# Moving the first group norm's statistics and first group sum for the next image to later steps of the software-pipelined attention body

A Trainium2 kernel in raw Bass, reviewed for correctness before it was run.

## The reference

~~~python
import numpy as np
import jax
import jax.numpy as jnp
def _softmax(x, axis=-1):
    return jax.nn.softmax(x, axis=axis)
def _gelu(x):
    return jax.nn.gelu(x, approximate=True)
def _silu(x):
    return jax.nn.silu(x)
def _sigmoid(x):
    return jax.nn.sigmoid(x)
def _layernorm(x, axis=-1, eps=1e-05):
    m = jnp.mean(x, axis=axis, keepdims=True)
    v = jnp.var(x, axis=axis, keepdims=True)
    return (x - m) / jnp.sqrt(v + eps)
def _scatter_add(tgt, idx, src, axis=0):
    return tgt.at[idx].add(src)
def _segment_sum(src, seg, n):
    return jax.ops.segment_sum(src, seg, n)
kernel_name = 'mk_conv_preact_d2_conv_nchw384_r2_e16f35'
def setup_inputs(seed: int=0):
    np.random.seed(seed)
    _w = jnp.asarray
    def _rec_inputs():
        import jax
        import jax.numpy as jnp
        _gk = jax.random.key(seed)
        x = -0.0001476 + 0.9999 * jax.random.normal(jax.random.fold_in(_gk, 1), (32, 192, 56, 56), jnp.float32)
        return x
    x = _rec_inputs()
    def _L0_conv_setup():
        import jax, jax.numpy as jnp
        import numpy as np
        WS, NH = (7, 12)
        DIM, B, H, W = (192, 32, 56, 56)
        def _rel_index(ws):
            coords = np.stack(np.meshgrid(np.arange(ws), np.arange(ws), indexing='ij')).reshape(2, -1)
            rel = (coords[:, :, None] - coords[:, None, :]).transpose(1, 2, 0)
            rel[..., 0] += ws - 1
            rel[..., 1] += ws - 1
            rel[..., 0] *= 2 * ws - 1
            return jnp.asarray(rel.sum(-1), dtype=jnp.int32)
        key = jax.random.key(seed)
        k1, k2, k3, k4, k5 = jax.random.split(key, 5)
        x = jax.random.normal(k1, (B, DIM, H, W), dtype=jnp.float32)
        w_qkv = jax.random.normal(k2, (3 * DIM, DIM), dtype=jnp.float32) * DIM ** (-0.5)
        w_proj = jax.random.normal(k3, (DIM, DIM), dtype=jnp.float32) * DIM ** (-0.5)
        b_proj = jax.random.normal(k4, (DIM,), dtype=jnp.float32) * 0.02
        bias_table = jax.random.normal(k5, ((2 * WS - 1) ** 2, NH), dtype=jnp.float32) * 0.02
        rel_index = _rel_index(WS)
        return {'x': x, 'w_qkv': w_qkv, 'w_proj': w_proj, 'b_proj': b_proj, 'bias_table': bias_table, 'rel_index': rel_index}
    _L0_conv_all = _L0_conv_setup()
    _L0_conv_in = {k: v for k, v in _L0_conv_all.items() if k in ('w_qkv', 'w_proj', 'b_proj', 'bias_table', 'rel_index')}
    del _L0_conv_all
    def _L1_conv_setup():
        import jax, jax.numpy as jnp
        from jax import lax
        import numpy as np
        H, W = (32, 32)
        K = 5
        SIGMA = 0.5
        CHAN_PER_POS = 8
        INIT_STRIDE = 16
        BATCH = 32
        def _num_offsets(h, w, s):
            ny = (h - s) // s * 2 + 1
            nx = (w - s) // s * 2 + 1
            return (ny, nx, ny * nx - 1)
        def _displace(x, off_int):
            _, _, _, h, w = x.shape
            def shift_one(xp, dxy):
                dx, dy = (dxy[0], dxy[1])
                ys = jnp.arange(h) - dy
                xs = jnp.arange(w) - dx
                ym = (ys >= 0) & (ys < h)
                xm = (xs >= 0) & (xs < w)
                ysc = jnp.clip(ys, 0, h - 1)
                xsc = jnp.clip(xs, 0, w - 1)
                out = xp[:, :, ysc][:, :, :, xsc]
                return out * (ym[:, None] & xm[None, :]).astype(xp.dtype)
            return jax.vmap(shift_one, in_axes=(1, 0), out_axes=1)(x, off_int)
        key = jax.random.key(seed)
        k1, k2 = jax.random.split(key)
        ny, nx, npos = _num_offsets(H, W, INIT_STRIDE)
        C = npos * CHAN_PER_POS
        x = jax.random.normal(k1, (BATCH, C, H, W), dtype=jnp.float32)
        offs = []
        for ih in range(-(ny // 2), ny // 2 + 1):
            for iw in range(-(nx // 2), nx // 2 + 1):
                if ih == 0 and iw == 0:
                    continue
                offs.append([iw * INIT_STRIDE, ih * INIT_STRIDE])
        offset = jnp.asarray(np.array(offs, dtype=np.float32))
        offset = offset + jax.random.uniform(k2, offset.shape, dtype=jnp.float32, minval=-0.4, maxval=0.4)
        return {'x': x, 'offset': offset}
    _L1_conv_all = _L1_conv_setup()
    _L1_conv_in = {k: v for k, v in _L1_conv_all.items() if k in ('offset',)}
    del _L1_conv_all
    return {'x': x, 'L0_conv_w_qkv': _L0_conv_in['w_qkv'], 'L0_conv_w_proj': _L0_conv_in['w_proj'], 'L0_conv_b_proj': _L0_conv_in['b_proj'], 'L0_conv_bias_table': _L0_conv_in['bias_table'], 'L0_conv_rel_index': _L0_conv_in['rel_index'], 'L1_conv_offset': _L1_conv_in['offset']}
def reference(x, L0_conv_w_qkv, L0_conv_w_proj, L0_conv_b_proj, L0_conv_bias_table, L0_conv_rel_index, L1_conv_offset):
    import jax
    import jax.numpy as jnp
    def _L0_conv_ref(x, w_qkv, w_proj, b_proj, bias_table, rel_index):
        import jax, jax.numpy as jnp
        import numpy as np
        WS, NH = (7, 12)
        DIM, B, H, W = (192, 32, 56, 56)
        def _rel_index(ws):
            coords = np.stack(np.meshgrid(np.arange(ws), np.arange(ws), indexing='ij')).reshape(2, -1)
            rel = (coords[:, :, None] - coords[:, None, :]).transpose(1, 2, 0)
            rel[..., 0] += ws - 1
            rel[..., 1] += ws - 1
            rel[..., 0] *= 2 * ws - 1
            return jnp.asarray(rel.sum(-1), dtype=jnp.int32)
        b, c, h, w = x.shape
        hd = c // NH
        scale = hd ** (-0.5)
        hh, ww = (h // WS, w // WS)
        qkv = jnp.einsum('bchw,oc->bohw', x, w_qkv)
        qkv = qkv.reshape(b, 3, NH, hd, hh, WS, ww, WS)
        qkv = qkv.transpose(1, 0, 4, 6, 2, 5, 7, 3).reshape(3, b * hh * ww, NH, WS * WS, hd)
        q, k, v = (qkv[0], qkv[1], qkv[2])
        bias = bias_table[rel_index].transpose(2, 0, 1)
        dots = jnp.einsum('wnid,wnjd->wnij', q, k) * scale + bias[None]
        attn = jax.nn.softmax(dots, axis=-1)
        out = jnp.einsum('wnij,wnjd->wnid', attn, v)
        out = out.reshape(b, hh, ww, NH, WS, WS, hd).transpose(0, 3, 6, 1, 4, 2, 5).reshape(b, c, h, w)
        out = jnp.einsum('bchw,oc->bohw', out, w_proj) + b_proj[None, :, None, None]
        return out
    def _L1_conv_ref(x, offset):
        import jax, jax.numpy as jnp
        from jax import lax
        import numpy as np
        H, W = (32, 32)
        K = 5
        SIGMA = 0.5
        CHAN_PER_POS = 8
        INIT_STRIDE = 16
        BATCH = 32
        def _num_offsets(h, w, s):
            ny = (h - s) // s * 2 + 1
            nx = (w - s) // s * 2 + 1
            return (ny, nx, ny * nx - 1)
        def _displace(x, off_int):
            _, _, _, h, w = x.shape
            def shift_one(xp, dxy):
                dx, dy = (dxy[0], dxy[1])
                ys = jnp.arange(h) - dy
                xs = jnp.arange(w) - dx
                ym = (ys >= 0) & (ys < h)
                xm = (xs >= 0) & (xs < w)
                ysc = jnp.clip(ys, 0, h - 1)
                xsc = jnp.clip(xs, 0, w - 1)
                out = xp[:, :, ysc][:, :, :, xsc]
                return out * (ym[:, None] & xm[None, :]).astype(xp.dtype)
            return jax.vmap(shift_one, in_axes=(1, 0), out_axes=1)(x, off_int)
        B, C, h, w = x.shape
        P = offset.shape[0]
        cpp = C // P
        off_round = jnp.round(offset)
        off_int = off_round.astype(jnp.int32)
        disp = _displace(x.reshape(B, P, cpp, h, w), off_int).reshape(B, C, h, w)
        sub = offset - lax.stop_gradient(off_round)
        c = K // 2
        jj, ii = jnp.meshgrid(jnp.arange(K, dtype=jnp.float32) - c, jnp.arange(K, dtype=jnp.float32) - c, indexing='xy')
        field = jnp.stack([jj, ii], axis=-1)
        d = field[None] + sub[:, None, None, :]
        kernel = jnp.exp(-jnp.sum(d * d, axis=-1) / (2.0 * SIGMA ** 2))
        kernel = kernel / jnp.sum(kernel, axis=(1, 2), keepdims=True)
        kw = jnp.repeat(kernel, cpp, axis=0)[:, None]
        out = lax.conv_general_dilated(disp, kw, window_strides=(1, 1), padding=[(c, c), (c, c)], feature_group_count=C, dimension_numbers=('NCHW', 'OIHW', 'NCHW'))
        return out
    def _gn(v, G=32, eps=1e-05):
        B_, C_, H_, W_ = v.shape
        g = v.reshape(B_, G, C_ // G, H_, W_)
        m = jnp.mean(g, axis=(2, 3, 4), keepdims=True)
        s = jnp.var(g, axis=(2, 3, 4), keepdims=True)
        return ((g - m) / jnp.sqrt(s + eps)).reshape(v.shape)
    def _ln_c(v, eps=1e-06):
        m = jnp.mean(v, axis=1, keepdims=True)
        s = jnp.var(v, axis=1, keepdims=True)
        return (v - m) / jnp.sqrt(s + eps)
    def _ln_t(v, eps=1e-05):
        m = jnp.mean(v, axis=-1, keepdims=True)
        s = jnp.var(v, axis=-1, keepdims=True)
        return (v - m) / jnp.sqrt(s + eps)
    def _to_tokens(v):
        B_, C_, H_, W_ = v.shape
        return v.reshape(B_, C_, H_ * W_).transpose(0, 2, 1)
    def _from_tokens(t, like):
        B_, C_, H_, W_ = like.shape
        return t.transpose(0, 2, 1).reshape(B_, C_, H_, W_)
    x = x + _L0_conv_ref(_gn(x), L0_conv_w_qkv, L0_conv_w_proj, L0_conv_b_proj, L0_conv_bias_table, L0_conv_rel_index)
    x = x + _L1_conv_ref(_gn(x), L1_conv_offset)
    return x
_drawn_inputs = setup_inputs
def setup_inputs(seed=0):
    import zlib
    import numpy as np
    out = dict(_drawn_inputs(seed))
    spreads = {}
    factors = {'L0_conv_bias_table': 8.0}
    for name, (base, spread) in spreads.items():
        noise = np.random.default_rng([zlib.crc32(name.encode()), seed]).standard_normal(out[name].shape)
        drawn = base * np.exp(spread * noise) if base else spread * noise
        out[name] = jnp.asarray(drawn.astype(out[name].dtype))
    for name, factor in factors.items():
        out[name] = (out[name] * factor).astype(out[name].dtype)
    return out
~~~

## The kernel before

This version passed the check below.

Parts that the change does not touch are left out, as marked.

~~~python
from contextlib import ExitStack
import numpy as np
import concourse.bass as bass
from concourse import mybir
F32 = mybir.dt.float32
F16 = mybir.dt.float16
I32 = mybir.dt.int32
ALU = mybir.AluOpType
ACT = mybir.ActivationFunctionType
AX = mybir.AxisListType
C, HW = 192, 56
CM, CT = 128, 64
WS, NH, HD = 7, 12, 16
NT = WS * WS
NWX = HW // WS
ROW = NWX * NT
TOK = HW * HW
CHUNK = 2 * ROW
NCH = TOK // CHUNK
PAIRS = NWX * NWX // 2
PPC = PAIRS // NCH
PPR = NWX // 2
NHP = NH // 2
DH = 4
DC = DH * NT
QPAD = 16
POS, CPP = 8, C // 8
CC = C // 2
BC = 6
NB = CC // BC
SY = 2 * HW
WSC = 256.0
PSC = 1024.0
ASC = 64.0
GROUPS = 32
CPG = C // GROUPS
EPS = 1e-5
TAPS, SIGMA = 5, 0.5
ROUND = 1.5 * 2.0 ** 23
FAR = 2.0 ** 20
NREL = (2 * WS - 1) ** 2
LATE_TAIL = 3
EARLY = 6
CF = {}
# ... lines 45 to 50 left out
NCF = _at
KEEP = CF["u0"][0]
def constants():
# ... lines 54 to 70 left out
    put("taps", np.tile(np.arange(TAPS) - TAPS // 2, (128, 1)))
# ... lines 72 to 84 left out
SET_HOT, SET_GAUSS, SET_ALL = 5, 23, 42
def build(nc, x, w_in, b_out, table, rel, offset, cf, ch, scratch, out):
    images = x.shape[0]
    ctx = ExitStack()
    with ctx:
        def sb(name, shape, dt):
            return ctx.enter_context(nc.sbuf_tensor(name, shape, dt))
        def pb(name, shape):
            return ctx.enter_context(nc.psum_tensor(name, shape, F32))
        def sem(name):
            return ctx.enter_context(nc.semaphore(name))
# ... lines 96 to 128 left out
        gst = [sb(f"gst{n}", [128, 12, 6], F32) for n in (1, 2)]
        gmv = [sb(f"gmv{n}", [128, 2, 2], F32) for n in (1, 2)]
        gmean = [sb(f"gmean{n}", [128, 2], F32) for n in (1, 2)]
        gd = [sb(f"gd{n}", [128, 2], F32) for n in (1, 2)]
        gv = [sb(f"gv{n}", [128, 2], F32) for n in (1, 2)]
        gve = [sb(f"gve{n}", [128, 2], F32) for n in (1, 2)]
        grs = [sb(f"grs{n}", [128, 2], F32) for n in (1, 2)]
# ... lines 136 to 147 left out
        pO = pb("pO", [128, 2, 2, 128])
        pV = pb("pV", [128, 512])
        pQ = pb("pQ", [128, 512])
        pM = pb("pM", [128, 512])
        S = {n: sem(n) for n in (
            "const_in", "setup", "setup_act", "setup_pe",
            "x_in", "x1_out", "xr_in", "y_out", "stack_q", "stack_k", "stack_t", "vst0", "vst1",
            "gn1_bn", "gn2_bn", "gn1_dve", "gn1_pe", "gn1_pool", "gn2_dve", "gn2_pe", "gn2_pool",
            "xnh_a", "xnl_p", "xtl_d",
            "qk_pe", "qk_act", "qk_dve", "v_pe", "v_act", "v_dve",
# ... lines 158 to 161 left out
        PER = {"x_in": 64, "x1_out": 128, "xr_in": 64, "y_out": 8 * 16, "stack_q": 192 * NCH,
               "stack_k": 192 * NCH, "stack_t": 192 * NCH, "gn1_bn": 12, "gn2_bn": 12, "gn1_dve": 8, "gn1_pe": 2, "gn1_pool": 2,
               "gn2_dve": 13, "gn2_pe": 3, "gn2_pool": 1, "xnh_a": 16, "xnl_p": 8,
               "xtl_d": 8, "qk_pe": 24, "qk_act": 24, "qk_dve": 24, "pj_pe": 16, "pj_act": 16,
# ... lines 166 to 346 left out
        def _(pe):
# ... lines 348 to 360 left out
            pe.wait_ge(S["setup"], SET_ALL)
            def group_sum(n, o, src):
                for col, (a, b) in enumerate((("gmm", "gtm"), ("gmt", "gtt"))):
                    pe.matmul(o[:, col:col + 1], const(a), src[:, 0:1], start=True, stop=False,
# ... lines 365 to 380 left out
            def values(i, step):
# ... lines 382 to 388 left out
                for k in (0, 1):
                    at = 2 * NT * ((2 * step + k) % (2 * PPC))
                    t, o = slice(at, at + 2 * NT), pV[0:2 * NT, C * k:C * k + C]
                    three(o, xnh[:, t], xnl[:, t], wmh[:, w], wml[:, w], stop=False)
                    pe.matmul(o, xnt[:, t], wth[:, w], start=False, stop=False, skip_group_check=True)
# ... lines 394 to 407 left out
                    for win in (0, 1):
                        half = slice(64 * win, 64 * win + 64)
                        pe.matmul(pS[half, bank, 0:NT * (h1 - h0)], addb[:, half], biasT[:, NT * h0:NT * h1],
                                  start=True, stop=False, skip_group_check=True)
                    for win in (0, 1):
                        t = NT * (2 * q + win)
                        for hp in range(h0 // 2, h1 // 2):
                            at = NT * (2 * hp - h0)
                            o = pS[64 * win:64 * win + 64, bank, at:at + 2 * NT]
                            mm = pe.matmul(o.rearrange("p (a j) -> p a j", a=2),
                                           qst[:, c % 2, CHUNK * hp + t:CHUNK * hp + t + 64],
                                           kst[:, c % 2, hp, :, t:t + NT], start=False, stop=True,
                                           skip_group_check=True)
                mm.then_inc(S["s_pe"], 1)
            def turn(i, p):
                pe.wait_ge(S["norm_p"], nth("norm_p", i, p + 1))
                if due("t_dve", i, p):
                    pe.wait_ge(S["t_dve"], nth("t_dve", i, p))
                for hp in range(NHP):
                    mm = pe.transpose(pT_[0:98, 128 * hp:128 * hp + 128],
                                      probn[:, p % 2, 98 * hp:98 * hp + 98], const("ident"))
                mm.then_inc(S["t_pe"], 1)
            def attend(i, p):
                pe.wait_ge(S["t_dve"], nth("t_dve", i, p + 1))
                g = p // PPR
                pe.wait_ge(S[f"vst{g % 2}"], nth(f"vst{g % 2}", i, 64 * (g // 2 + 1)))
                if p % 2 == 0:
                    if due("o_dve", i, p // 2):
                        pe.wait_ge(S["o_dve"], nth("o_dve", i, p // 2))
                for win in (0, 1):
                    for hps in (range(4), range(4, NHP)):
                        for k, (a, b) in enumerate(((0, 0), (1, 0), (0, 1))):
                            for hp in hps:
                                r = 32 * (hp % 4)
                                mm = pe.matmul(pO[r:r + 32, p % 2, hp // 4, NT * win:NT * win + NT],
                                               vv[:, g % 2, win, p % PPR, a, hp::NHP],
                                               pT[0:98, p % 2, b, 2 * hp + win, :],
                                               start=(k == 0), stop=(k == 2), skip_group_check=True)
                mm.then_inc(S["o_pe"], 1)
            def project(i, r, tail):
                if due("pj_act", i, 2 * r):
                    pe.wait_ge(S["pj_act"], nth("pj_act", i, 2 * r))
                pe.wait_ge(S["o_dve"], nth("o_dve", i, 2 * r + 2))
                at = 3 * C + CT * tail
                w, o = slice(at, at + CM), (tail_bank(r) if tail else pV)[:, 0:ROW]
                three(o, wmh[:, w], wml[:, w], om[:, r % 2, 0, :], om[:, r % 2, 1, :], stop=False)
                pe.matmul(o, wth[:, w], ot[:, r % 2, :], start=False, stop=False, skip_group_check=True)
                pe.matmul(o, wtl[:, w], ot[:, r % 2, :], start=False, stop=True,
                          skip_group_check=True).then_inc(S["pj_pe"], 1)
            def blur(i, b, stage):
                if stage == 0:
                    pe.wait_ge(S["xcl_p"], nth("xcl_p", i, b + 1))
                    if b == 0:
                        pe.wait_ge(S["gn2_dve"], nth("gn2_dve", i, 13))
                    else:
                        pe.wait_ge(S["y_dve"], nth("y_dve", i, b))
                    src = xc
                else:
                    pe.wait_ge(S["z_dve"], nth("z_dve", i, b + 1))
                    src = z
                m = 2 * (b // (CPP // 2 // BC)) + (1 if stage == 0 else 0)
                for j in range(BC // 2):
                    k = slice(SY * j, SY * j + SY)
                    mm = three(pM[0:SY, k], src[:, b % 2, 0, k], src[:, b % 2, 1, k],
                               amat[:, 0, m, :], amat[:, 1, m, :])
                mm.then_inc(S["c1_pe" if stage == 0 else "c2_pe"], 1)
            def body(i, prev, att, nxt):
                for p in range(PAIRS):
                    was = before(proj_step, p, prev, att, nxt)
                    if p >= 2 and att or p < 2 and prev:
                        attend(i if p >= 2 else i - 1, (p - 2) % PAIRS)
                    b = blur_step(p, 12, prev)
                    if b is not None:
                        blur(i - 1, b, 0)
                    if p >= 1 and att or p < 1 and prev:
                        turn(i if p >= 1 else i - 1, (p - 1) % PAIRS)
                    if nxt and p in (13, 17):
                        pe.wait_ge(S["gn1_dve"], nth("gn1_dve", i + 1, 3 if p == 13 else 7))
                    v = v_step(p, att, nxt)
                    for n, row, tail in was:
                        if v and not tail:
                            pe.wait_ge(S["pj_act"], nth("pj_act", i + n, 2 * row + 1))
                    if v:
                        values(i + v[0], v[1])
                    if att if p < PAIRS - 1 else nxt:
                        scores(i + (p + 1) // PAIRS, (p + 1) % PAIRS)
                    u = before(v_step, p, prev, att, nxt)
                    for n, row, tail in proj_step(p, prev, att):
                        if not tail and u:
                            pe.wait_ge(S["v_dve"], nth("v_dve", i + u[0], u[1] + 1))
                        w, c = divmod(p // PPC + 1, NCH)
                        if tail and row < NWX - 1 and (nxt if w else att):
                            pe.wait_ge(S["qk_dve"], nth("qk_dve", i + w, 6 * c + 6))
                        if tail and row == NWX - 1 and due("y_dve", i - 1, 0):
                            pe.wait_ge(S["y_dve"], nth("y_dve", i - 1, 0))
                        project(i + n, row, tail)
                    q = qk_step(p, att, nxt)
                    for n, row, tail in was:
                        if q and tail and row < NWX - 1:
                            pe.wait_ge(S["pj_act"], nth("pj_act", i + n, 2 * row + 2))
                    if q:
                        qk(i + q[0], q[1], q[2])
                    if b is not None:
                        blur(i - 1, b, 1)
                    if nxt and p in (12, 16):
                        if u:
                            pe.wait_ge(S["v_dve"], nth("v_dve", i + u[0], u[1] + 1))
                        pe.wait_ge(S["gn1_dve"], nth("gn1_dve", i + 1, 2 if p == 12 else 6))
                        group_sum(1, pV, gmv[0][:, :, 0] if p == 12 else gv[0]).then_inc(S["gn1_pe"], 1)
                    if prev and p == 5:
                        pe.wait_ge(S["pj_act"], nth("pj_act", i - 1, 16))
                        pe.wait_ge(S["gn2_dve"], nth("gn2_dve", i - 1, 2))
                        group_sum(2, pM, gmv[1][:, :, 0]).then_inc(S["gn2_pe"], 1)
                    if prev and p == 6:
                        pe.wait_ge(S["gn2_dve"], nth("gn2_dve", i - 1, 6))
                        group_sum(2, pM, gv[1]).then_inc(S["gn2_pe"], 1)
                    if prev and p == 9:
                        pe.wait_ge(S["gn2_dve"], nth("gn2_dve", i - 1, 12))
                        o = pM[0:SY, 0:2 * CC].rearrange("p (a c) -> p a c", a=2)
                        pe.matmul(o[:, :, 0:CM // 2], const("lm"), cmain, start=True, stop=True,
                                  skip_group_check=True)
                        pe.matmul(o[:, :, CM // 2:CC], const("lm", CT), ctail, start=True, stop=True,
                                  skip_group_check=True).then_inc(S["gn2_pe"], 1)
            bodies(pe, body)
        @block.scalar
        def _(act):
            act.wait_ge(S["setup"], SET_GAUSS)
            act.activation(gauss, gauss, ACT.Exp, scale=-1.0 / (2 * SIGMA ** 2)).then_inc(S["setup_act"], 1)
            act.activation(tapv, tapv, ACT.Exp, scale=-1.0 / (2 * SIGMA ** 2)).then_inc(S["setup_act"], 1)
            act.wait_ge(S["setup"], SET_ALL)
            def norm(i, c, s):
                row, tail = 2 * c + s % 2, s // 2
                act.wait_ge(S["gn1_pool"], nth("gn1_pool", i, 2))
                done = PPC // 2 * (c - 1) - (0 if s % 2 else 2)
                if due("v_pe", i, done):
                    act.wait_ge(S["v_pe"], nth("v_pe", i, done))
                if due("qk_pe", i, 6 * (c - 1)):
                    act.wait_ge(S["qk_pe"], nth("qk_pe", i, 6 * (c - 1)))
                if tail:
                    act.wait_ge(S["xnl_p"], nth("xnl_p", i, 2 * c + s - 1))
                elif due("xtl_d", i, 2 * c + s - 1):
                    act.wait_ge(S["xtl_d"], nth("xtl_d", i, 2 * c + s - 1))
                t = slice(ROW * (row % 4), ROW * (row % 4) + ROW)
                if tail:
                    h, u = 64 * (row // 4), slice(ROW * (row % 4), ROW * (row % 4) + ROW)
                    src, g = windows(xt[h:h + 64, par(i), u]), slice(h, h + 64)
                    hi, full = xnt[0:64, t], xnf[0:64, s % 2, :]
                else:
                    src, g = windows(xm[:, par(i), ROW * row:ROW * row + ROW]), slice(0, 128)
                    hi, full = xnh[:, t], xnf[:, s % 2, :]
                for o in (full, hi):
                    a = act.activation(wmajor(o), src, ACT.Identity, bias=gbias[g, tail:tail + 1],
                                       scale=grs[0][g, tail:tail + 1])
                a.then_inc(S["xnh_a"], 1)
            def qk_hi(i, c, g):
                act.wait_ge(S["qk_pe"], nth("qk_pe", i, 6 * c + g + 1))
                if g == 0 and due("stack_q", i, 192 * c):
                    act.wait_ge(S["stack_q"], nth("stack_q", i, 192 * c))
                if g == 2 and due("stack_k", i, 192 * c):
                    act.wait_ge(S["stack_k"], nth("stack_k", i, 192 * c))
                if g == 4 and due("stack_t", i, 192 * c):
                    act.wait_ge(S["stack_t"], nth("stack_t", i, 192 * c))
                blk, t = g // 2, slice(ROW * (g % 2), ROW * (g % 2) + ROW)
                qs = -HD ** -0.5 / WSC
                if blk == 0:
                    act.activation(qks[:, 0, t], pQ[:, 0:ROW], ACT.Copy, scale=qs).then_inc(S["qk_act"], 1)
                elif blk == 1:
                    act.activation(qks[:, 2, t], pQ[:, 0:ROW], ACT.Copy, scale=const("kmask")[:, 0:1])
                    act.activation(qks[:, 3, t], pQ[:, 0:ROW], ACT.Copy,
                                   scale=const("kmask")[:, 1:2]).then_inc(S["qk_act"], 1)
                else:
                    act.activation(mix[:, 0, t], pQ[:, 0:ROW], ACT.Copy, scale=const("tscale"))
                    act.activation(mix[64:128, 1, t], pQ[64:128, 0:ROW], ACT.Copy,
                                   scale=const("kmask")[64:128, 1:2]).then_inc(S["qk_act"], 1)
            def v_hi(i, step):
                act.wait_ge(S["v_pe"], nth("v_pe", i, step + 1))
                g = step // 2
                if due(f"vst{g % 2}", i, 64 * (g // 2)):
                    act.wait_ge(S[f"vst{g % 2}"], nth(f"vst{g % 2}", i, 64 * (g // 2)))
                act.activation(v_out(step, 0), pairs2(pV[0:98, 0:2 * C]), ACT.Copy,
                               scale=1.0 / WSC).then_inc(S["v_act"], 1)
            def direct(i, p):
                act.wait_ge(S["max_d"], nth("max_d", i, 2 * p + 1))
                if due("norm_p", i, p - 1):
                    act.wait_ge(S["norm_p"], nth("norm_p", i, p - 1))
# ... lines 593 to 615 left out
            def project_out(i, r, tail):
# ... lines 617 to 623 left out
                else:
                    act.activation(pjt[:, 0, :], pV[:, 0:ROW], ACT.Identity, bias=bp[:, 0:1],
                                   scale=1.0 / WSC).then_inc(S["pj_act"], 1)
            def body(i, prev, att, nxt):
# ... lines 628 to 662 left out
        def _(dve):
# ... lines 664 to 736 left out
                    return dve.scalar_tensor_tensor(out=o, in0=ps[rows], scalar=scale, in1=hi,
                                                    op0=ALU.mult, op1=ALU.subtract)
                a, k = slice(0, 128), const("kmask")
                if blk == 0:
                    last = low(qks[:, 1, t], qks[:, 0, t], a, qs)
                elif blk == 1:
                    for odd in (0, 1):
                        last = low(qks[:, 4 + odd, t], qks[:, 2 + odd, t], a, k[:, odd:odd + 1])
                else:
                    low(mix[:, 2, t], mix[:, 0, t], a, const("tscale"))
                    a = slice(64, 128)
                    last = low(mix[a, 3, t], mix[a, 1, t], a, k[a, 1:2])
                last.then_inc(S["qk_dve"], 1)
            def v_lo(i, step):
                dve.wait_ge(S["v_act"], nth("v_act", i, step + 1))
                dve.scalar_tensor_tensor(out=v_out(step, 1), in0=pairs2(pV[0:98, 0:2 * C]), scalar=1.0 / WSC,
                                         in1=v_out(step, 0), op0=ALU.mult,
                                         op1=ALU.subtract).then_inc(S["v_dve"], 1)
            def maximum(i, p):
                dve.wait_ge(S["s_pe"], nth("s_pe", i, p + 1))
                dve.tensor_reduce(mx[:, p % 2, 0:DH], heads(pS[:, 0, 0:DC]), AX.X, ALU.min).then_inc(S["max_d"], 1)
                dve.tensor_reduce(mx[:, p % 2, DH:NH], heads(pS[:, 1, 0:NH * NT - DC]), AX.X,
                                  ALU.min).then_inc(S["max_d"], 1)
            def subtract(i, p):
                dve.wait_ge(S["max_d"], nth("max_d", i, 2 * p + 2))
                if due("norm_p", i, p - 1):
                    dve.wait_ge(S["norm_p"], nth("norm_p", i, p - 1))
                dve.tensor_tensor(heads(prob[:, p % 2, DC:]), heads(pS[:, 1, 0:NH * NT - DC]),
                                  spread(mx[:, p % 2, DH:NH], NT), ALU.subtract).then_inc(S["sub_d"], 1)
            def denominators(i, p):
                dve.wait_ge(S["exp_a"], nth("exp_a", i, p + 1))
                dve.tensor_reduce(den[:, p % 2, DH:NH], heads(prob[:, p % 2, DC:]), AX.X,
                                  ALU.add).then_inc(S["sum_d"], 1)
            def inverse(i, p):
                dve.wait_ge(S["sum_d"], nth("sum_d", i, p + 1))
                dve.reciprocal(den[:, p % 2, :], den[:, p % 2, :]).then_inc(S["rden_d"], 1)
            def turned_lo(i, p):
                dve.wait_ge(S["t_act"], nth("t_act", i, p + 1))
                dve.scalar_tensor_tensor(out=pT[0:98, p % 2, 1], in0=turned(), scalar=PSC,
                                         in1=pT[0:98, p % 2, 0], op0=ALU.mult,
                                         op1=ALU.subtract).then_inc(S["t_dve"], 1)
            def out_lo(i, k):
                dve.wait_ge(S["o_act"], nth("o_act", i, k + 1))
                r, t = k // 2, slice(196 * (k % 2), 196 * (k % 2) + 196)
                dve.scalar_tensor_tensor(out=pairs2(om[:, r % 2, 1, t]), in0=pO[:, :, 0, 0:98], scalar=1.0 / PSC,
                                         in1=pairs2(om[:, r % 2, 0, t]), op0=ALU.mult, op1=ALU.subtract)
                dve.scalar_tensor_tensor(out=pairs2(ot[64:128, r % 2, t]), in0=pO[0:64, :, 1, 0:98],
                                         scalar=1.0 / PSC, in1=pairs2(ot[0:64, r % 2, t]), op0=ALU.mult,
                                         op1=ALU.subtract).then_inc(S["o_dve"], 1)
            def aggregate(n, i):
                name = f"gn{n + 1}_dve"
                dve.bn_aggr(gmv[n][:, 0, :], gst[n][:, 0:8, :]).then_inc(S[name], 1)
                dve.bn_aggr(gmv[n][:, 1, :], gst[n][:, 8:12, :]).then_inc(S[name], 1)
            def center(n, i, ps):
                name = f"gn{n + 1}_dve"
                dve.wait_ge(S[f"gn{n + 1}_pe"], nth(f"gn{n + 1}_pe", i, 1))
                dve.tensor_copy(gmean[n][:, :], ps[:, 0:2]).then_inc(S[name], 1)
                dve.wait_ge(S[name], nth(name, i, 3))
                dve.tensor_tensor(gd[n][:, :], gmv[n][:, :, 0], gmean[n][:, :], ALU.subtract).then_inc(S[name], 1)
                dve.wait_ge(S[name], nth(name, i, 4))
                dve.tensor_tensor(gd[n][:, :], gd[n][:, :], gd[n][:, :], ALU.mult).then_inc(S[name], 1)
                dve.wait_ge(S[name], nth(name, i, 5))
                dve.tensor_tensor(gv[n][:, :], gd[n][:, :], gmv[n][:, :, 1], ALU.add).then_inc(S[name], 1)
            def add_eps(n, i, ps):
                dve.wait_ge(S[f"gn{n + 1}_pe"], nth(f"gn{n + 1}_pe", i, 2))
                dve.tensor_scalar(gve[n][:, :], ps[:, 0:2], EPS, None, ALU.add).then_inc(S[f"gn{n + 1}_dve"], 1)
            def body(i, prev, att, nxt):
                for p in range(PAIRS):
                    rows = [(n, r) for n, on in ((0, att), (-1, prev)) for r in range(NWX)
                            if on and p == PPR * r + 8 + n * PAIRS]
                    for n, r in rows:
                        dve.wait_ge(S["x1_p"], nth("x1_p", i + n, 2 * r + 1))
                    if prev and p == 4:
                        dve.wait_ge(S["x1_p"], nth("x1_p", i - 1, 16))
                    if prev and p == 5:
                        dve.wait_ge(S["gn2_bn"], nth("gn2_bn", i - 1, 12))
                    if nxt and p == 8:
                        dve.wait_ge(S["x_in"], nth("x_in", i + 1, 64))
                    if nxt and p == 12:
                        dve.wait_ge(S["gn1_bn"], nth("gn1_bn", i + 1, 12))
                    if p >= 2 and att or p < 2 and prev:
                        turned_lo(i if p >= 2 else i - 1, (p - 2) % PAIRS)
                    if prev and p == 5:
                        aggregate(1, i - 1)
                    if nxt and p == 12:
                        aggregate(0, i + 1)
                    b = blur_step(p, 13, prev)
                    if b is not None:
                        dve.wait_ge(S["c2_pe"], nth("c2_pe", i - 1, b + 1))
                        y = xr[:, BC * HW * b:BC * HW * (b + 1)]
                        dve.scalar_tensor_tensor(out=y, in0=pM[0:SY, 0:3 * SY], scalar=1.0 / ASC, in1=y,
                                                 op0=ALU.mult, op1=ALU.add).then_inc(S["y_dve"], 1)
                    if att:
                        maximum(i, p)
                    if att:
                        subtract(i, p)
                    m = norm_step(p - 1, att, nxt)
                    if m and m[2] >= 2:
                        tail_lo(i + m[0], m[1], m[2])
                    if prev and p == 10:
                        dve.wait_ge(S["gn2_pe"], nth("gn2_pe", i - 1, 3))
                        dve.tensor_copy(coef[:, :, :], pM[0:SY, 0:2 * CC].rearrange("p (a c) -> p a c", a=2)
                                        ).then_inc(S["gn2_dve"], 1)
                    v = before(v_step, p, prev, att, nxt)
                    if v:
                        v_lo(i + v[0], v[1])
                    if nxt and p == 13:
                        center(0, i + 1, pV)
                    if nxt and p == 17:
                        add_eps(0, i + 1, pV)
                        dve.tensor_scalar(gneg[:, :], gmean[0][:, :], -1.0, None, ALU.mult).then_inc(S["gn1_dve"], 1)
                    if prev and p == 7:
                        add_eps(1, i - 1, pM)
                    q = before(qk_step, p, prev, att, nxt)
                    if q:
                        qk_lo(i + q[0], q[1], q[2])
                    if p % 2 and (p >= 3 and att or p < 3 and prev):
                        out_lo(i if p >= 3 else i - 1, ((p - 3) % PAIRS) // 2)
                    if prev and p == 6:
                        center(1, i - 1, pM)
                    if att:
                        denominators(i, p)
                    b = blur_step(p, 12, prev)
                    if b is not None:
                        dve.wait_ge(S["z_act"], nth("z_act", i - 1, b + 1))
                        dve.scalar_tensor_tensor(out=z[:, b % 2, 1, :], in0=pM[0:SY, 0:3 * SY], scalar=1.0 / ASC,
                                                 in1=z[:, b % 2, 0, :], op0=ALU.mult,
                                                 op1=ALU.subtract).then_inc(S["z_dve"], 1)
                    if att:
                        inverse(i, p)
                    for n, r in rows:
                        dve.bn_stats(gst[1][:, r, :], xm[:, par(i + n), ROW * r:ROW * r + ROW]
                                     ).then_inc(S["gn2_bn"], 1)
                    if prev and p == 4:
                        for t in range(4):
                            dve.bn_stats(gst[1][:, 8 + t, :],
                                         xt[:, par(i - 1), ROW * t:ROW * t + ROW]).then_inc(S["gn2_bn"], 1)
                    if nxt and 8 <= p < 12:
                        for r in range(3 * (p - 8), 3 * (p - 8) + 3):
                            src = xm[:, par(i + 1), ROW * r:ROW * r + ROW] if r < 8 else \
                                xt[:, par(i + 1), ROW * (r - 8):ROW * (r - 7)]
                            dve.bn_stats(gst[0][:, r, :], src).then_inc(S["gn1_bn"], 1)
                    if prev and p == 8:
                        dve.wait_ge(S["gn2_pool"], nth("gn2_pool", i - 1, 1))
                        dve.scalar_tensor_tensor(out=gnb[:, :], in0=gmean[1][:, :], scalar=-1.0, in1=grs[1][:, :],
                                                 op0=ALU.mult, op1=ALU.mult).then_inc(S["gn2_dve"], 1)
                        dve.wait_ge(S["gn2_dve"], nth("gn2_dve", i - 1, 8))
                        if due("xcl_p", i - 1, 0):
                            dve.wait_ge(S["xcl_p"], nth("xcl_p", i - 1, 0))
                        for n, g in enumerate((grs[1], gnb)):
                            dve.tensor_scalar(cmain[:, n, :], const("sm"), g[:, 0:1], None,
                                              ALU.mult).then_inc(S["gn2_dve"], 1)
                            dve.tensor_scalar(ctail[:, n, :], const("sm", CT)[:, 0:CT // 2], g[0:64, 1:2], None,
                                              ALU.mult).then_inc(S["gn2_dve"], 1)
            bodies(dve, body)
        @block.gpsimd
        def _(pool):
            pool.wait_ge(S["setup"], SET_ALL)
            def norm_lo(i, c, s):
                row = 2 * c + s
                pool.wait_ge(S["xnh_a"], nth("xnh_a", i, 4 * c + s + 1))
                t = slice(ROW * (row % 4), ROW * (row % 4) + ROW)
                pool.tensor_tensor(xnl[:, t], xnf[:, s, :], xnh[:, t], ALU.subtract).then_inc(S["xnl_p"], 1)
                pool.wait_ge(S["xnl_p"], nth("xnl_p", i, 2 * c + s + 1))
            def add_residual(i, r, tail):
                pool.wait_ge(S["pj_act"], nth("pj_act", i, 2 * r + tail + 1))
                pool.wait_ge(S["xnh_a"], nth("xnh_a", i, 4 * (r // 2) + 4))
                if tail:
                    h, t = 64 * (r // 4), slice(ROW * (r % 4), ROW * (r % 4) + ROW)
                    v, a = windows(xt[h:h + 64, par(i), t]), wmajor(pjt[h:h + 64, 1, :])
                else:
                    v, a = windows(xm[:, par(i), ROW * r:ROW * r + ROW]), wmajor(pjt[:, 0, :])
                pool.tensor_tensor(v, v, a, ALU.add).then_inc(S["x1_p"], 1)
                pool.wait_ge(S["x1_p"], nth("x1_p", i, 2 * r + tail + 1))
            def body(i, prev, att, nxt):
                for p in range(PAIRS):
                    if nxt and p == 18:
                        pool.wait_ge(S["gn1_dve"], nth("gn1_dve", i + 1, 8))
                        if due("xnh_a", i, 16):
                            pool.wait_ge(S["xnh_a"], nth("xnh_a", i, 16))
                        pool.tensor_tensor(grs[0][:, :], gve[0][:, :], mhalf[:, :],
                                           ALU.pow).then_inc(S["gn1_pool"], 1)
                        pool.wait_ge(S["gn1_pool"], nth("gn1_pool", i + 1, 1))
                        pool.tensor_tensor(gbias[:, :], gneg[:, :], grs[0][:, :], ALU.mult).then_inc(S["gn1_pool"], 1)
                        pool.wait_ge(S["gn1_pool"], nth("gn1_pool", i + 1, 2))
                    b = blur_step(p, 11, prev)
                    if b is not None:
                        pool.wait_ge(S["xch_a"], nth("xch_a", i - 1, b + 1))
                        pool.tensor_tensor(xc[:, b % 2, 1, :], xcf[0:SY, b % 2, :], xc[:, b % 2, 0, :],
                                           ALU.subtract).then_inc(S["xcl_p"], 1)
                        pool.wait_ge(S["xcl_p"], nth("xcl_p", i - 1, b + 1))
                    b = blur_step(p, 10, prev)
                    if b is not None:
                        if b == 0:
                            pool.wait_ge(S["xr_in"], nth("xr_in", i - 1, 64))
                            pool.wait_ge(S["gn2_dve"], nth("gn2_dve", i - 1, 13))
                        cols = slice(BC * b, BC * b + BC)
                        v = xcf[0:SY, b % 2, :].rearrange("p (c x) -> p c x", x=HW)
                        src = xr[:, BC * HW * b:BC * HW * (b + 1)].rearrange("p (c x) -> p c x", x=HW)
                        pool.tensor_tensor(v, src, spread(coef[:, 0, cols], HW), ALU.mult).then_inc(S["xcm_p"], 1)
                        pool.wait_ge(S["xcm_p"], nth("xcm_p", i - 1, b + 1))
                        pool.tensor_tensor(v, v, spread(coef[:, 1, cols], HW), ALU.add).then_inc(S["xcf_p"], 1)
                        pool.wait_ge(S["xcf_p"], nth("xcf_p", i - 1, b + 1))
                    n = norm_step(p - 1, att, nxt)
                    if n and n[2] < 2:
                        norm_lo(i + n[0], n[1], n[2])
                    for n, row, tail in before(proj_step, p, prev, att, nxt):
                        add_residual(i + n, row, tail)
                    if prev and p == 8:
                        pool.wait_ge(S["gn2_dve"], nth("gn2_dve", i - 1, 7))
                        pool.tensor_tensor(grs[1][:, :], gve[1][:, :], mhalf[:, :],
                                           ALU.pow).then_inc(S["gn2_pool"], 1)
                        pool.wait_ge(S["gn2_pool"], nth("gn2_pool", i - 1, 1))
                    if att:
                        pool.wait_ge(S["rden_d"], nth("rden_d", i, p + 1))
# ... lines 952 to 957 left out
def kernel(x, L0_conv_w_qkv, L0_conv_w_proj, L0_conv_b_proj, L0_conv_bias_table, L0_conv_rel_index,
# ... lines 959 to 971 left out
    aps = [nc.dram_tensor(n, a.shape, mybir.dt.from_np(a.dtype), kind="ExternalInput").ap()
           for n, a in arrays.items()]
    scratch = nc.dram_tensor("x1_scratch", (C, TOK), F32, kind="Internal").ap()
    out = nc.dram_tensor("out_0", x.shape, F32, kind="ExternalOutput").ap()
# ... lines 976 to 979 left out
~~~

## The change

While image i runs attention, the body also prepares the first group norm of image i+1. The change starts that work two steps later: `bn_stats` on steps 10 to 13 instead of 8 to 11, the aggregation and mean group sum on step 14, and the centering on step 15. The variance sum stays on step 16 and `add_eps` on step 17, so the chain becomes back to back. The later `x_in` wait gives the load of the next image more time, and the small sums still borrow the bank `pV`.

~~~diff
--- before.py
+++ after.py
@@ -480,10 +480,10 @@
                     if b is not None:
                         blur(i - 1, b, 0)
                     if p >= 1 and att or p < 1 and prev:
                         turn(i if p >= 1 else i - 1, (p - 1) % PAIRS)
-                    if nxt and p in (13, 17):
-                        pe.wait_ge(S["gn1_dve"], nth("gn1_dve", i + 1, 3 if p == 13 else 7))
+                    if nxt and p in (15, 17):
+                        pe.wait_ge(S["gn1_dve"], nth("gn1_dve", i + 1, 3 if p == 15 else 7))
                     v = v_step(p, att, nxt)
                     for n, row, tail in was:
                         if v and not tail:
                             pe.wait_ge(S["pj_act"], nth("pj_act", i + n, 2 * row + 1))
@@ -508,13 +508,13 @@
                     if q:
                         qk(i + q[0], q[1], q[2])
                     if b is not None:
                         blur(i - 1, b, 1)
-                    if nxt and p in (12, 16):
+                    if nxt and p in (14, 16):
                         if u:
                             pe.wait_ge(S["v_dve"], nth("v_dve", i + u[0], u[1] + 1))
-                        pe.wait_ge(S["gn1_dve"], nth("gn1_dve", i + 1, 2 if p == 12 else 6))
-                        group_sum(1, pV, gmv[0][:, :, 0] if p == 12 else gv[0]).then_inc(S["gn1_pe"], 1)
+                        pe.wait_ge(S["gn1_dve"], nth("gn1_dve", i + 1, 2 if p == 14 else 6))
+                        group_sum(1, pV, gmv[0][:, :, 0] if p == 14 else gv[0]).then_inc(S["gn1_pe"], 1)
                     if prev and p == 5:
                         pe.wait_ge(S["pj_act"], nth("pj_act", i - 1, 16))
                         pe.wait_ge(S["gn2_dve"], nth("gn2_dve", i - 1, 2))
                         group_sum(2, pM, gmv[1][:, :, 0]).then_inc(S["gn2_pe"], 1)
@@ -809,17 +809,17 @@
                     if prev and p == 4:
                         dve.wait_ge(S["x1_p"], nth("x1_p", i - 1, 16))
                     if prev and p == 5:
                         dve.wait_ge(S["gn2_bn"], nth("gn2_bn", i - 1, 12))
-                    if nxt and p == 8:
+                    if nxt and p == 10:
                         dve.wait_ge(S["x_in"], nth("x_in", i + 1, 64))
-                    if nxt and p == 12:
+                    if nxt and p == 14:
                         dve.wait_ge(S["gn1_bn"], nth("gn1_bn", i + 1, 12))
                     if p >= 2 and att or p < 2 and prev:
                         turned_lo(i if p >= 2 else i - 1, (p - 2) % PAIRS)
                     if prev and p == 5:
                         aggregate(1, i - 1)
-                    if nxt and p == 12:
+                    if nxt and p == 14:
                         aggregate(0, i + 1)
                     b = blur_step(p, 13, prev)
                     if b is not None:
                         dve.wait_ge(S["c2_pe"], nth("c2_pe", i - 1, b + 1))
@@ -839,9 +839,9 @@
                                         ).then_inc(S["gn2_dve"], 1)
                     v = before(v_step, p, prev, att, nxt)
                     if v:
                         v_lo(i + v[0], v[1])
-                    if nxt and p == 13:
+                    if nxt and p == 15:
                         center(0, i + 1, pV)
                     if nxt and p == 17:
                         add_eps(0, i + 1, pV)
                         dve.tensor_scalar(gneg[:, :], gmean[0][:, :], -1.0, None, ALU.mult).then_inc(S["gn1_dve"], 1)
@@ -870,10 +870,10 @@
                     if prev and p == 4:
                         for t in range(4):
                             dve.bn_stats(gst[1][:, 8 + t, :],
                                          xt[:, par(i - 1), ROW * t:ROW * t + ROW]).then_inc(S["gn2_bn"], 1)
-                    if nxt and 8 <= p < 12:
-                        for r in range(3 * (p - 8), 3 * (p - 8) + 3):
+                    if nxt and 10 <= p < 14:
+                        for r in range(3 * (p - 10), 3 * (p - 10) + 3):
                             src = xm[:, par(i + 1), ROW * r:ROW * r + ROW] if r < 8 else \
                                 xt[:, par(i + 1), ROW * (r - 8):ROW * (r - 7)]
                             dve.bn_stats(gst[0][:, r, :], src).then_inc(S["gn1_bn"], 1)
                     if prev and p == 8:
~~~

## The check

The check is the build for the chip, then a run in the instruction-level simulator with its race detector on. The run must end, and the outputs must be finite and agree with the reference within bounds. The ways it can end:

A. it passes
B. a data race: two accesses to the same memory (SBUF, PSUM or DRAM) that nothing orders, a PSUM bank conflict among them
C. a semaphore race: a wait that different increments can meet, or an increment or clear that is not ordered with a wait and can change what the wait sees
D. deadlock or hang: instructions wait on each other for ever, whether the build finds the cycle, the simulator stops, or the run times out
E. NaN or inf turns up in an output or on the way
F. wrong values: finite, but they differ from the reference by more than the check allows
G. a read of memory that was never written or still holds another tile's data, or an access out of bounds
H. the build refuses the kernel: no space, an operand or instruction that the hardware rules do not allow, or a check of the builder such as low-precision accumulation
I. the chip stops the program with an error

## The review, before the run

The riskiest resource is the PSUM bank `pV`. Three PE producers share it: `values` (read by `v_hi` and `v_lo`), the main `project` (read by ACT in `project_out`), and `group_sum(1, pV, ...)` (read by DVE in `center` and `add_eps`).

**Who owns `pV` at each step.** `v_step` and `proj_step` are not shown, so their phases have to come from the visible waits.
- A main projection waits `v_dve` for `u`, the value step at p-1. `values` waits `pj_act` for a main projection at p-1 (`was`). Neither waits for the other inside one step, so they must occupy opposite parities.
- The old group sums at 12 and 16 also wait on `u`, and the old PE waits at 13 and 17 sit just before `values`. Value steps are therefore odd and main projections even.
- Row r's last `attend` (pair 4r+3) is at step 4r+5, and `out_lo` with k = 2r+1 is also at 4r+5. DVE waits `x1_p` 2r+1 at step 4r+8 (`p == PPR * r + 8`), and Pool adds the residual one step after the projection. An even step between these is 4r+6.
- The alternative, multiples of 4, would have collided with the old sums at 12 and 16, which passed.
- Main projections are therefore at 6, 10, 14, 18 and so on. That also explains why the old code left 14 empty between 13 and 16.

**Step 14 after the change, with `att` and `nxt` true.**
1. PE runs `project(i, 2, 0)`, which writes `pV[:, 0:392]` and raises `pj_pe` to 5 within image i.
2. ACT then reads `pV[:, 0:ROW]` into `pjt[:, 0, :]` and raises `pj_act` to 5.
3. Later in the same PE step, `group_sum(1, pV, gmv[0][:, :, 0] ...)` writes `pV` columns 0 and 1 with `start=True`.

The waits before item 3 are `v_dve` for the values of step 13 and `gn1_dve` 2. The first was already met before the projection. The second comes from `aggregate(0, i + 1)`, which DVE issues near the top of its step 14, with no dependence on ACT's projection read.

Nothing waits for `pj_act` 5. The wait that would do so, `2 * row + 1` through `was`, stands before `values` at step 15, after the group sum. Compare the gn2 sum at step 5, which does wait `pj_act` 16 before taking `pM`.

The PE write and the ACT read of the same bytes are therefore unordered. If the sum lands first, the projection also loses two columns. DVE's `center` can then read `pV` while ACT still reads that bank. The Trainium skill's PSUM page counts any two engines on one bank and quadrant at once as a collision, reads included.

**Checked and safe.**
- `gn1_bn`: steps 10 to 13 still give 12 increments, r = 0..11, and the wait for 12 is at step 14.
- `gn1_dve`: 2 from aggregate, 4 from center, then `gve` and `gneg`, total 8. The PE waits 2, 3, 6, 7 and Pool's 8 still match.
- `gn1_pe`: 2 per image, read in order.
- `x_in`: waited for at step 10, before the first `bn_stats` in the same step.
- Deadlock: PE's wait at 14 needs only DVE's early step 14. DVE's center at 15 needs the PE sum at 14 and scores for pair 15, which PE issues before that sum. PE's wait at 16 needs DVE's step 15. No cycle is visible.
- `values` at 15 waits `gn1_dve` 3, so `center` reads its two columns before they are overwritten.
- The sum at 16 follows the values of 15 through `u`. No main projection is at 16, and `add_eps` at 17 is guarded by `gn1_dve` 7.
- Numerics, shapes and operands of the moved instructions are unchanged.

The prologue body without attention has no projection at 14, so the fault begins with the first body that has both `att` and `nxt`.

Least trust: the group sum on `pV` at step 14, straight after the main projection of row 2.

Chances: A 7%, B 84%, C 1%, D 2%, E 0.5%, F 4%, G 0.5%, H 0.5%, I 0.5%.

Forecast: B.

## The result

The version failed with a data race.

~~~text
PsumBankConflict: PSUM bank conflict (core 0): Activation READ(pV) and the earlier PE WRITE(pV) both use PSUM bank 5, partitions 0-31, and nothing orders them: the earlier instruction is PE instruction #1226 and engine Activation is only synchronized with PE instructions through #1217. Two engines may not access one 2048-byte PSUM bank within the same 32-partition quadrant at the same time, reads included and whether or not their bytes overlap (here partitions 0-127 on PE and 0-127 on Activation): the bank is one single-ported RAM per partition and the hardware does not arbitrate. On trn2 the NEFF runs to completion and NRT reports TRAINIUM_NC_ERROR_TYPE_PSUM_COLLISION (NRT_EXEC_COMPLETED_WITH_ERR, code 1004), a colliding read can return corrupted data and a colliding Activation or DVE write is mostly dropped; measured for every pairing of a PE write, an Activation read or write and a DVE read or write in one block, clean across quadrants and across banks. Order the two with a semaphore wait, or put them on different banks. (neuron-cc's scheduler fences such pairs, in a pass concourse does not run; Tile serializes the accesses to each PSUM bank.)
Prior Instruction I-2421 :  PE Matmult out=[dt.float32@pV_set+1:[[512, 128], [1, 1]]] in=[dt.float32@gmv1_set+2:[[4, 128], [2, 1]], dt.float32@cst_set+512:[[819, 128], [1, 128]]] start_tensor_calc=False stop_tensor_calc=True tile_size=(128, 128) tile_position=(0, 0)  update:S[gn1_pe]++1
Current Instruction I-10800 : ACT Activation wait:S[x1_p]>=3 out=[dt.float32@pjt_set:[[784, 128], [1, 392]]] in=[dt.float32@pV_set:[[512, 128], [1, 392]], dt.float32@bp_set:[[2, 128], [1, 1]], 0.00390625, 0] func=ActivationFunctionType.Identity  update:S[pj_act]++1
~~~

## The repair

A later version passed the same check. Against the failing version:

~~~diff
--- before.py
+++ after.py
@@ -475,20 +475,20 @@
                 for p in range(PAIRS):
                     was = before(proj_step, p, prev, att, nxt)
                     if p >= 2 and att or p < 2 and prev:
                         attend(i if p >= 2 else i - 1, (p - 2) % PAIRS)
                     b = blur_step(p, 12, prev)
                     if b is not None:
                         blur(i - 1, b, 0)
                     if p >= 1 and att or p < 1 and prev:
                         turn(i if p >= 1 else i - 1, (p - 1) % PAIRS)
-                    if nxt and p in (15, 17):
-                        pe.wait_ge(S["gn1_dve"], nth("gn1_dve", i + 1, 3 if p == 15 else 7))
+                    if nxt and p in (13, 17):
+                        pe.wait_ge(S["gn1_dve"], nth("gn1_dve", i + 1, 3 if p == 13 else 7))
                     v = v_step(p, att, nxt)
                     for n, row, tail in was:
                         if v and not tail:
                             pe.wait_ge(S["pj_act"], nth("pj_act", i + n, 2 * row + 1))
                     if v:
                         values(i + v[0], v[1])
                     if att if p < PAIRS - 1 else nxt:
                         scores(i + (p + 1) // PAIRS, (p + 1) % PAIRS)
                     u = before(v_step, p, prev, att, nxt)
@@ -503,23 +503,23 @@
                         project(i + n, row, tail)
                     q = qk_step(p, att, nxt)
                     for n, row, tail in was:
                         if q and tail and row < NWX - 1:
                             pe.wait_ge(S["pj_act"], nth("pj_act", i + n, 2 * row + 2))
                     if q:
                         qk(i + q[0], q[1], q[2])
                     if b is not None:
                         blur(i - 1, b, 1)
-                    if nxt and p in (14, 16):
+                    if nxt and p in (12, 16):
                         if u:
                             pe.wait_ge(S["v_dve"], nth("v_dve", i + u[0], u[1] + 1))
-                        pe.wait_ge(S["gn1_dve"], nth("gn1_dve", i + 1, 2 if p == 14 else 6))
-                        group_sum(1, pV, gmv[0][:, :, 0] if p == 14 else gv[0]).then_inc(S["gn1_pe"], 1)
+                        pe.wait_ge(S["gn1_dve"], nth("gn1_dve", i + 1, 2 if p == 12 else 6))
+                        group_sum(1, pV, gmv[0][:, :, 0] if p == 12 else gv[0]).then_inc(S["gn1_pe"], 1)
                     if prev and p == 5:
                         pe.wait_ge(S["pj_act"], nth("pj_act", i - 1, 16))
                         pe.wait_ge(S["gn2_dve"], nth("gn2_dve", i - 1, 2))
                         group_sum(2, pM, gmv[1][:, :, 0]).then_inc(S["gn2_pe"], 1)
                     if prev and p == 6:
                         pe.wait_ge(S["gn2_dve"], nth("gn2_dve", i - 1, 6))
                         group_sum(2, pM, gv[1]).then_inc(S["gn2_pe"], 1)
                     if prev and p == 9:
                         pe.wait_ge(S["gn2_dve"], nth("gn2_dve", i - 1, 12))
@@ -806,25 +806,25 @@
                             if on and p == PPR * r + 8 + n * PAIRS]
                     for n, r in rows:
                         dve.wait_ge(S["x1_p"], nth("x1_p", i + n, 2 * r + 1))
                     if prev and p == 4:
                         dve.wait_ge(S["x1_p"], nth("x1_p", i - 1, 16))
                     if prev and p == 5:
                         dve.wait_ge(S["gn2_bn"], nth("gn2_bn", i - 1, 12))
                     if nxt and p == 10:
                         dve.wait_ge(S["x_in"], nth("x_in", i + 1, 64))
-                    if nxt and p == 14:
+                    if nxt and p == 12:
                         dve.wait_ge(S["gn1_bn"], nth("gn1_bn", i + 1, 12))
                     if p >= 2 and att or p < 2 and prev:
                         turned_lo(i if p >= 2 else i - 1, (p - 2) % PAIRS)
                     if prev and p == 5:
                         aggregate(1, i - 1)
-                    if nxt and p == 14:
+                    if nxt and p == 12:
                         aggregate(0, i + 1)
                     b = blur_step(p, 13, prev)
                     if b is not None:
                         dve.wait_ge(S["c2_pe"], nth("c2_pe", i - 1, b + 1))
                         y = xr[:, BC * HW * b:BC * HW * (b + 1)]
                         dve.scalar_tensor_tensor(out=y, in0=pM[0:SY, 0:3 * SY], scalar=1.0 / ASC, in1=y,
                                                  op0=ALU.mult, op1=ALU.add).then_inc(S["y_dve"], 1)
                     if att:
                         maximum(i, p)
@@ -834,19 +834,19 @@
                     if m and m[2] >= 2:
                         tail_lo(i + m[0], m[1], m[2])
                     if prev and p == 10:
                         dve.wait_ge(S["gn2_pe"], nth("gn2_pe", i - 1, 3))
                         dve.tensor_copy(coef[:, :, :], pM[0:SY, 0:2 * CC].rearrange("p (a c) -> p a c", a=2)
                                         ).then_inc(S["gn2_dve"], 1)
                     v = before(v_step, p, prev, att, nxt)
                     if v:
                         v_lo(i + v[0], v[1])
-                    if nxt and p == 15:
+                    if nxt and p == 13:
                         center(0, i + 1, pV)
                     if nxt and p == 17:
                         add_eps(0, i + 1, pV)
                         dve.tensor_scalar(gneg[:, :], gmean[0][:, :], -1.0, None, ALU.mult).then_inc(S["gn1_dve"], 1)
                     if prev and p == 7:
                         add_eps(1, i - 1, pM)
                     q = before(qk_step, p, prev, att, nxt)
                     if q:
                         qk_lo(i + q[0], q[1], q[2])
@@ -865,20 +865,20 @@
                     if att:
                         inverse(i, p)
                     for n, r in rows:
                         dve.bn_stats(gst[1][:, r, :], xm[:, par(i + n), ROW * r:ROW * r + ROW]
                                      ).then_inc(S["gn2_bn"], 1)
                     if prev and p == 4:
                         for t in range(4):
                             dve.bn_stats(gst[1][:, 8 + t, :],
                                          xt[:, par(i - 1), ROW * t:ROW * t + ROW]).then_inc(S["gn2_bn"], 1)
-                    if nxt and 10 <= p < 14:
-                        for r in range(3 * (p - 10), 3 * (p - 10) + 3):
+                    if nxt and 10 <= p < 12:
+                        for r in range(6 * (p - 10), 6 * (p - 10) + 6):
                             src = xm[:, par(i + 1), ROW * r:ROW * r + ROW] if r < 8 else \
                                 xt[:, par(i + 1), ROW * (r - 8):ROW * (r - 7)]
                             dve.bn_stats(gst[0][:, r, :], src).then_inc(S["gn1_bn"], 1)
                     if prev and p == 8:
                         dve.wait_ge(S["gn2_pool"], nth("gn2_pool", i - 1, 1))
                         dve.scalar_tensor_tensor(out=gnb[:, :], in0=gmean[1][:, :], scalar=-1.0, in1=grs[1][:, :],
                                                  op0=ALU.mult, op1=ALU.mult).then_inc(S["gn2_dve"], 1)
                         dve.wait_ge(S["gn2_dve"], nth("gn2_dve", i - 1, 8))
                         if due("xcl_p", i - 1, 0):
~~~

## Which parts matter

Each of these was run through the same check:

- only the part of the repair at lines 484 to 485 (from `if nxt and p in (15, 17):`) of the failing version: deadlocked ("DeadlockException: Deadlock detected! / simulate(): machine quiescent with 23 timeline(s) still parked — deadlock: /   core 0 I-10457: parked on SemWait { wait: SyncWait { sync_type: semaphore, id: 117, ant_name: Some("gn1_pool"), wait_mode: sem_ge_imm, wait_value: Some(2), wait_reg: None }, receive_overhead_ns: 8 }")
- only the part of the repair at lines 512 to 516 (from `if nxt and p in (14, 16):`) of the failing version: deadlocked ("DeadlockException: Deadlock detected! / simulate(): machine quiescent with 31 timeline(s) still parked — deadlock: /   core 0 I-10762: parked on SemWait { wait: SyncWait { sync_type: semaphore, id: 141, ant_name: Some("o_pe"), wait_mode: sem_ge_imm, wait_value: Some(12), wait_reg: None }, receive_overhead_ns: 8 }")
- only the part of the repair at lines 815 to 815 (from `if nxt and p == 14:`) of the failing version: deadlocked ("DeadlockException: Deadlock detected! / simulate(): machine quiescent with 39 timeline(s) still parked — deadlock: /   core 0 I-10457: parked on SemWait { wait: SyncWait { sync_type: semaphore, id: 117, ant_name: Some("gn1_pool"), wait_mode: sem_ge_imm, wait_value: Some(2), wait_reg: None }, receive_overhead_ns: 8 }")
- only the part of the repair at lines 821 to 821 (from `if nxt and p == 14:`) of the failing version: failed with a data race ("RaceCondition: Single-core race (core 0) / READ(gst1) without proper synchronization with prior op WRITE(gst1) which is DVE instruction #43, but this READ is only synchronized with DVE instructions through #42. / Prior Instruction I-13236 : DVE BNStats wait:S[x_in]>=64 out=[dt.float32@gst1_set:[[72, 128], [1, 6]]] in=[dt.float32@xm_set:[[6272, 128], [1, 392]]]  update:S[gn1_bn]++1")
- only the part of the repair at lines 843 to 843 (from `if nxt and p == 15:`) of the failing version: deadlocked ("DeadlockException: Deadlock detected! / simulate(): machine quiescent with 39 timeline(s) still parked — deadlock: /   core 0 I-10457: parked on SemWait { wait: SyncWait { sync_type: semaphore, id: 117, ant_name: Some("gn1_pool"), wait_mode: sem_ge_imm, wait_value: Some(2), wait_reg: None }, receive_overhead_ns: 8 }")
- the repair without its part at lines 484 to 485 (from `if nxt and p in (15, 17):`) of the failing version: failed with a data race ("PsumBankConflict: PSUM bank conflict (core 0): PE WRITE(pV) and the earlier DVE READ(pV) both use PSUM bank 5, partitions 0-31, and nothing orders them: the earlier instruction is DVE instruction #211 and engine PE is only synchronized with DVE instructions through #207. Two engines may not access one 2048-byte PSUM bank within the same 32-partition quadrant at the same time, reads included and whether or not their bytes overlap (here partitions 0-127 on DVE and 0-97 on PE): the bank is one single-ported RAM per partition and the hardware does not arbitr")

## Why

**The fault.** Two lines of PE's step 14 write the same PSUM bank with no wait on the reader between them. The main projection runs first: `project(i + n, row, tail)` fills `pV[:, 0:ROW]`. Later in the same step, `if nxt and p in (14, 16):` runs `group_sum(1, pV, gmv[0][:, :, 0] ...)`, which writes columns 0 and 1.

The projection is read by ACT's `act.activation(pjt[:, 0, :], pV[:, 0:ROW], ...)`, which raises `pj_act`. At the sum, PE's printed waits are on `v_dve` and on `gn1_dve` 2. The second comes from `aggregate(0, i + 1)` on DVE, which does not depend on ACT's read. The wait for this read, `2 * row + 1`, stands before `values` in step 15.

**The message.** The PE matmul writes `pV_set+1` from `gmv1_set+2` and raises `gn1_pe`, so it is the mean sum. The ACT instruction reads 392 columns of `pV` into `pjt` and waits `x1_p` 3. Pool reaches 3 with row 1's main residual (2*1+0+1). This fits row 2 of image 0 waiting for its `pjt` half, though the wait's own line is left out. ACT is ordered only through PE #1217, and the sum is #1226. The checker saw the sum first, so the projection's first columns were already overwritten; this is more than a shared bank.

**The repair.** It puts the mean sum back on step 12, which has no main projection. `values` at step 11 has by then waited for ACT's read of the projection of step 10. The `u` wait covers the reads of those values. The order is real, so this is a cure. The `x_in` wait stays at step 10.

- **Lines 512 to 516** move the sum, the part that removes the conflict. Alone they deadlock. In code order, PE has the sum's wait at step 12, then `attend` of pair 11 at step 13. DVE has `out_lo` 5 at step 13, then `aggregate` at step 14. PE waits for `aggregate`, DVE is held at `out_lo` by `o_act`, and the printed park is on `o_pe` 12, which pair 11 would raise. That this park is ACT's, and ACT's step from `o_pe` to `o_act`, are inferred, since those lines are left out.
- **Line 821** moves `aggregate` to step 12. Alone it reads `gst` before the wait for `gn1_bn`, and the run reports that race.
- **Line 815** moves that wait to step 12. Alone, DVE has issued 6 of 12 `bn_stats` and waits for its own later steps.
- **Line 843** moves `center` to step 13. Alone, DVE waits for `gn1_pe` before its own step 14 `aggregate`, which PE's sum needs.
- **Lines 484 to 485** move PE's wait for `center` to step 13. Alone, PE waits before issuing the step 14 sum that `center` needs. The repair without them races: `values` (PE, partitions 0-97) overwrites `pV` with nothing ordering it after DVE's read of partitions 0-127, the shape of `center`'s copy.
- **The loop `10 <= p < 12`**, six rows per step, does not touch `pV`. It finishes all twelve statistics by step 12 while keeping the later load. It was not run alone or left out; without it the step 12 wait for 12 should park DVE as in the line 815 run (not run).

**Not settled.** The definitions of `proj_step` and `v_step` are left out, so step 14 for row 2 is inferred from waits, though the message agrees. Keeping the sum at 14 behind a `pj_act` wait was not run, and whether that would deadlock or stall is open.

## On a chip

It can fail there too. The Trainium skill's PSUM page says two engines in one bank and quadrant at once raise a collision error and can give colliding reads wrong data. By the code, the sum also overwrites columns 0 and 1 of an unread projection whenever it lands first; which happens on a chip depends on timing that nothing shown measures.

## The review in hindsight

The review named the letter and the cause. The deciding step was placing the main projections from visible waits: last `attend` of row r at step 4r+5, the wait for `x1_p` at 4r+8, and Pool one step after the projection, so 4r+6 and hence step 14 for row 2. It then took the waits at the moved sum and found none for `pj_act` 5, while the wait that would serve stands before `values` at step 15. The contrast with the `pj_act` 16 wait before the `pM` sum was a good check. The tool's `x1_p` value 3 fits the row it named, and it rightly ruled out the body without attention. No real flaw shows in what the runs cover.

## What to carry to other kernels

When work that borrows a shared PSUM bank moves to another pipeline step, list every user of the bank around the new step and find the wait that covers each reader still in flight. Freedom at the old step may have come from the schedule rather than from a wait. Move the whole chain together: here each single part of the repair that was run alone either deadlocked or raced.
